# Group norm, single-head spatial self-attention, output projection and residual in fp32

A Trainium2 kernel in raw Bass, and a series of changes to it. Each change is traced through the code, then its result is given.

The kernel first folds the weights into two 512 by 512 products, `g` for query-key and `u` for value-output, and turns the biases into per-channel vectors, `out_bias` within batch 0. It then runs 16 unrolled batches: group norm, a per-key bias, `t = g.T h` plus bias, scores with keys on partitions, softmax over the keys, values, output and the residual add into `xs`. Every operand of the large matmuls is split into an fp32r high and low part, and `three` issues three products into one of seven PSUM banks of `ring`, taken in turn. The scalar engine makes the high parts and the exponentials, the vector engine the low parts, maxima, sums and scaling, gpsimd the reductions across partitions, and the sync queue moves data. Raw semaphores with running counts order all of this, and `bank_free` makes the tensor engine wait until a bank's last reader is done.

## The reference

~~~python
import numpy as np
import jax
import jax.numpy as jnp
def _softmax(x, axis=-1):
    return jax.nn.softmax(x, axis=axis)
def _gelu(x):
    return jax.nn.gelu(x, approximate=True)
def _silu(x):
    return jax.nn.silu(x)
def _sigmoid(x):
    return jax.nn.sigmoid(x)
def _layernorm(x, axis=-1, eps=1e-5):
    m = jnp.mean(x, axis=axis, keepdims=True)
    v = jnp.var(x, axis=axis, keepdims=True)
    return (x - m) / jnp.sqrt(v + eps)
def _scatter_add(tgt, idx, src, axis=0):
    return tgt.at[idx].add(src)
def _segment_sum(src, seg, n):
    return jax.ops.segment_sum(src, seg, n)
kernel_name = 'mk_conv_seq_d1_conv_nchw512_abba49'
def setup_inputs(seed: int = 0):
    np.random.seed(seed)
    _w = jnp.asarray
    def _rec_inputs():
        import jax
        import jax.numpy as jnp
        _gk = jax.random.key(seed)
        x = 7.22e-05 + 1 * jax.random.normal(jax.random.fold_in(_gk, 1), (16, 512, 32, 32), jnp.float32)
        return x
    x = _rec_inputs()
    def _L0_conv_setup():
        import jax, jax.numpy as jnp
        import numpy as np
        import math
        B, C, H, W = (16, 512, 32, 32)
        GROUPS = 32
        EPS = 1e-05
        def group_norm(x, w, b):
            Bx, Cx, Hx, Wx = x.shape
            xg = x.reshape(Bx, GROUPS, Cx // GROUPS, Hx, Wx)
            mean = xg.mean(axis=(2, 3, 4), keepdims=True)
            var = xg.var(axis=(2, 3, 4), keepdims=True)
            xg = (xg - mean) * jax.lax.rsqrt(var + EPS)
            xn = xg.reshape(Bx, Cx, Hx, Wx)
            return xn * w[None, :, None, None] + b[None, :, None, None]
        key = jax.random.key(seed)
        ks = jax.random.split(key, 4)
        x = jax.random.normal(ks[0], (B, C, H, W), dtype=jnp.float32)
        gn_w = jnp.ones((C,), dtype=jnp.float32)
        gn_b = jnp.zeros((C,), dtype=jnp.float32)
        qkv_w = jax.random.normal(ks[1], (3 * C, C), dtype=jnp.float32) * (1.0 / math.sqrt(C))
        qkv_b = jnp.zeros((3 * C,), dtype=jnp.float32)
        out_w = jax.random.normal(ks[2], (C, C), dtype=jnp.float32) * (1.0 / math.sqrt(C))
        out_b = jnp.zeros((C,), dtype=jnp.float32)
        return {'x': x, 'gn_w': gn_w, 'gn_b': gn_b, 'qkv_w': qkv_w, 'qkv_b': qkv_b, 'out_w': out_w, 'out_b': out_b}
    _L0_conv_all = _L0_conv_setup()
    _L0_conv_in = {k: v for k, v in _L0_conv_all.items() if k in ('gn_w', 'gn_b', 'qkv_w', 'qkv_b', 'out_w', 'out_b', )}
    del _L0_conv_all
    return {
        "x": x,
        "L0_conv_gn_w": _L0_conv_in["gn_w"],
        "L0_conv_gn_b": _L0_conv_in["gn_b"],
        "L0_conv_qkv_w": _L0_conv_in["qkv_w"],
        "L0_conv_qkv_b": _L0_conv_in["qkv_b"],
        "L0_conv_out_w": _L0_conv_in["out_w"],
        "L0_conv_out_b": _L0_conv_in["out_b"],
    }
def reference(x, L0_conv_gn_w, L0_conv_gn_b, L0_conv_qkv_w, L0_conv_qkv_b, L0_conv_out_w, L0_conv_out_b):
    import jax
    import jax.numpy as jnp
    def _L0_conv_ref(x, gn_w, gn_b, qkv_w, qkv_b, out_w, out_b):
        import jax, jax.numpy as jnp
        import numpy as np
        import math
        B, C, H, W = (16, 512, 32, 32)
        GROUPS = 32
        EPS = 1e-05
        def group_norm(x, w, b):
            Bx, Cx, Hx, Wx = x.shape
            xg = x.reshape(Bx, GROUPS, Cx // GROUPS, Hx, Wx)
            mean = xg.mean(axis=(2, 3, 4), keepdims=True)
            var = xg.var(axis=(2, 3, 4), keepdims=True)
            xg = (xg - mean) * jax.lax.rsqrt(var + EPS)
            xn = xg.reshape(Bx, Cx, Hx, Wx)
            return xn * w[None, :, None, None] + b[None, :, None, None]
        Bx, Cx, Hx, Wx = x.shape
        N = Hx * Wx
        h = group_norm(x, gn_w, gn_b)
        hf = h.reshape(Bx, Cx, N)
        qkv = jnp.einsum('oc,bcn->bon', qkv_w, hf) + qkv_b[None, :, None]
        q, k, v = jnp.split(qkv, 3, axis=1)
        q = q.transpose(0, 2, 1)
        v = v.transpose(0, 2, 1)
        scale = 1.0 / math.sqrt(Cx)
        attn = jnp.einsum('bnc,bcm->bnm', q, k) * scale
        attn = jax.nn.softmax(attn, axis=-1)
        o = jnp.einsum('bnm,bmc->bnc', attn, v)
        o = o.transpose(0, 2, 1)
        o = jnp.einsum('oc,bcn->bon', out_w, o) + out_b[None, :, None]
        return x + o.reshape(Bx, Cx, Hx, Wx)
    def _gn(v, G=32, eps=1e-5):
        B_, C_, H_, W_ = v.shape
        g = v.reshape(B_, G, C_ // G, H_, W_)
        m = jnp.mean(g, axis=(2, 3, 4), keepdims=True)
        s = jnp.var(g, axis=(2, 3, 4), keepdims=True)
        return ((g - m) / jnp.sqrt(s + eps)).reshape(v.shape)
    def _ln_c(v, eps=1e-6):
        m = jnp.mean(v, axis=1, keepdims=True)
        s = jnp.var(v, axis=1, keepdims=True)
        return (v - m) / jnp.sqrt(s + eps)
    def _ln_t(v, eps=1e-5):
        m = jnp.mean(v, axis=-1, keepdims=True)
        s = jnp.var(v, axis=-1, keepdims=True)
        return (v - m) / jnp.sqrt(s + eps)
    def _to_tokens(v):
        B_, C_, H_, W_ = v.shape
        return v.reshape(B_, C_, H_ * W_).transpose(0, 2, 1)
    def _from_tokens(t, like):
        B_, C_, H_, W_ = like.shape
        return t.transpose(0, 2, 1).reshape(B_, C_, H_, W_)
    x = _L0_conv_ref(x, L0_conv_gn_w, L0_conv_gn_b, L0_conv_qkv_w, L0_conv_qkv_b, L0_conv_out_w, L0_conv_out_b)
    return x
_drawn_inputs = setup_inputs
def setup_inputs(seed=0):
    import zlib
    import numpy as np
    out = dict(_drawn_inputs(seed))
    spreads = {'L0_conv_gn_w': (1.0, 0.6),
     'L0_conv_gn_b': (0.0, 0.1),
     'L0_conv_qkv_b': (0.0, 0.1),
     'L0_conv_out_b': (0.0, 0.1)}
    factors = {}
    for name, (base, spread) in spreads.items():
        noise = np.random.default_rng([zlib.crc32(name.encode()), seed]).standard_normal(out[name].shape)
        drawn = base * np.exp(spread * noise) if base else spread * noise
        out[name] = jnp.asarray(drawn.astype(out[name].dtype))
    for name, factor in factors.items():
        out[name] = (out[name] * factor).astype(out[name].dtype)
    return out
~~~

## The kernel

This version passes the check below.

~~~python
from contextlib import ExitStack
import numpy as np
import concourse.bass as bass
from concourse import mybir
FP32 = mybir.dt.float32
FP32R = mybir.dt.float32r
ALU = mybir.AluOpType
ACT = mybir.ActivationFunctionType
AX = mybir.AxisListType
P = 128
B, C, H, W = 16, 512, 32, 32
N = H * W
GROUPS = 32
EPS = 1e-5
SCALE = 1.0 / float(C) ** 0.5
CT = C // P
MT = N // P
HALF = 512
NB = N // HALF
DMA = 16
T0, S0, S1, V0, A0, UNITS = 0, 8, 16, 24, 32, 40
RING = 7
BQ, BK, BV, GW, GB, BO = (CT * i for i in range(6))
def attention_kernel(nc, x, wq, wk, wv, wo_t, cols, block_avg, ident, out):
    x_v = x.rearrange("b (k p) n -> b p k n", p=P)
    out_v = out.rearrange("b (k p) n -> b p k n", p=P)
    w_v = [[w.rearrange("(k p) n -> p k n", p=P) for w in pair] for pair in ((wk, wq), (wv, wo_t))]
    ctx = ExitStack()
    with ctx:
        def sb(name, shape, dt=FP32):
            return ctx.enter_context(nc.sbuf_tensor(name, shape, dt))
        def sem(name):
            return ctx.enter_context(nc.semaphore(name))
        xs = sb("xs", [P, 2, CT, N])
        h_hi, h_lo = (sb(f"h_{s}", [P, CT, N], FP32R) for s in ("hi", "lo"))
        tv_hi, tv_lo = (sb(f"tv_{s}", [P, CT * N], FP32R) for s in ("hi", "lo"))
        p_hi, p_lo = (sb(f"p_{s}", [P, NB, MT, HALF], FP32R) for s in ("hi", "lo"))
        g_hi, g_lo = (sb(f"g_{s}", [P, CT, C], FP32R) for s in ("hi", "lo"))
        u_hi, u_lo = (sb(f"u_{s}", [P, CT, C], FP32R) for s in ("hi", "lo"))
        stage = sb("stage", [P, MT, HALF])
        run_max, all_max, run_sum, all_sum, inv = (
            sb(n, [P, HALF]) for n in ("run_max", "all_max", "run_sum", "all_sum", "inv"))
        col = sb("col", [P, 6 * CT])
        avg = sb("avg", [P, P])
        eye = sb("eye", [P, 1, P])
        ones = sb("ones", [P, 1])
        stats = sb("stats", [P, CT, NB, 6])
        mv = sb("mv", [P, CT, 2])
        gmean, dmean, spread, veps, rstd, h_scale, shift, h_bias, minus_half = (
            sb(n, [P, CT]) for n in ("gmean", "dmean", "spread", "veps", "rstd", "h_scale", "shift", "h_bias",
                                     "minus_half"))
        key_raw, keybias = sb("key_raw", [P, MT]), sb("keybias", [P, MT])
        t_bias, k_dir, out_bias = (sb(n, [P, CT]) for n in ("t_bias", "k_dir", "out_bias"))
        bb, bb_sum, bqk = sb("bb", [P, CT]), sb("bb_sum", [P, 1]), sb("bqk", [P, 1])
        ring = ctx.enter_context(nc.psum_tensor("ring", [P, RING, HALF], FP32))
        small = ctx.enter_context(nc.psum_tensor("small", [P, HALF], FP32))
        ps_mean, ps_var, ps_ob = (small[:, c:c + CT] for c in (16, 24, 48))
        ps_kd, ps_tb = (ring[:, 6, c:c + CT] for c in (32, 40))
        t_hi, t_lo = (t[:, :].rearrange("p (k n) -> p k n", k=CT) for t in (tv_hi, tv_lo))
        v_hi, v_lo = (t[:, :].rearrange("p (m c) -> p m c", m=MT) for t in (tv_hi, tv_lo))
        raw = [xs[:, 1, :, :].rearrange("p k n -> p (k n)").rearrange("p (k n) -> p k n", k=MT), stage]
        w_hi, w_lo = ([t[:, w, :, :] for w in range(2)] for t in (p_hi, p_lo))
        weighted = [run_max, all_max, run_sum]
        chunk = all_sum
        later_full = stage[:, :, :].rearrange("p m n -> p (m n)").rearrange("p (k n) -> p k n", k=CT)
        def h_full(b):
            return later_full if b else xs[:, 1, :, :]
        def bank(u):
            return ring[:, (u + 1) % RING, :]
        s_col = sem("cols_loaded")
        s_avg, s_eye = sem("avg_loaded"), sem("eye_loaded")
        s_w = [[sem(f"weights{w}_loaded{k}") for k in range(CT)] for w in range(2)]
        s_x = [sem(f"x_loaded{k}") for k in range(CT)]
        s_stored = [sem(f"stored{k}") for k in range(CT)]
        s_ones, s_half = sem("ones_set"), sem("minus_half_set")
        s_whi = [sem(f"weights{w}_hi_done") for w in range(2)]
        s_wlo = [sem(f"weights{w}_lo_done") for w in range(2)]
        s_weighted = [sem(f"rows_weighted{v}") for v in range(3)]
        s_chunk = [None] + [sem(f"chunk_weighted{v}") for v in (1, 2)]
        s_prod = [sem(f"product{w}_done") for w in range(2)]
        s_prod_hi = [sem(f"product{w}_hi_done") for w in range(2)]
        s_prod_lo = [sem(f"product{w}_lo_done") for w in range(2)]
        s_bb, s_bqk = sem("bias_dot_step"), sem("bias_dot_done")
        s_vec, s_vec_sb = sem("weight_vector_done"), sem("weight_vectors_copied")
        s_unit = sem("unit_done")
        s_stats, s_aggr = sem("stats_done"), sem("channel_stats_done")
        s_mean, s_var = sem("group_mean_done"), sem("group_var_done")
        s_norm, s_rstd = sem("norm_step"), sem("rstd_done")
        s_hf, s_hhi, s_hlo = sem("h_full_done"), sem("h_hi_done"), sem("h_lo_done")
        s_dot, s_dotall = sem("key_dot_step"), sem("key_dot_all")
        s_kstep, s_kb = sem("keybias_step"), sem("keybias_done")
        s_thi, s_tlo = sem("t_hi_done"), sem("t_lo_done")
        s_vhi, s_vlo = sem("v_hi_done"), sem("v_lo_done")
        s_copied = sem("scores_copied")
        s_rmax, s_allmax = sem("max_step"), sem("max_all")
        s_sub, s_exp = sem("max_subtracted"), sem("exp_done")
        s_phi, s_plo = sem("p_hi_done"), sem("p_lo_done")
        s_rsum = [sem(f"sum_step{nb}") for nb in range(NB)]
        s_allsum, s_inv = sem("sum_all"), sem("inverse_done")
        s_scaled, s_result = sem("output_scaled"), sem("result_done")
        s_carrier = sem("wait_carrier")
        NORM = 8
        def lone_wait(eng, which, count):
            eng.wait_ge(which, count)
            eng.sem_inc(s_carrier, 1)
        block = ctx.enter_context(nc.Block())
        @block.sync
        def _(sp):
            for k in range(CT):
                for side in range(2):
                    sp.dma_start(raw[0][:, 2 * k + side, :], w_v[0][side][:, k, :]).then_inc(s_w[0][k], DMA)
                if k == 0:
                    sp.dma_start(col[:, :], cols).then_inc(s_col, DMA)
            for k in range(CT):
                sp.dma_start(xs[:, 0, k, :], x_v[0, :, k, :]).then_inc(s_x[k], DMA)
            sp.dma_start(avg[:, :], block_avg).then_inc(s_avg, DMA)
            for k in range(CT):
                for side in range(2):
                    sp.dma_start(raw[1][:, 2 * k + side, :], w_v[1][side][:, k, :]).then_inc(s_w[1][k], DMA)
            sp.dma_start(eye[:, 0, :], ident).then_inc(s_eye, DMA)
            sp.wait_ge(s_kb, 1)
            for k in range(CT):
                sp.dma_start(xs[:, 1, k, :], x_v[1, :, k, :]).then_inc(s_x[k], DMA)
            for b in range(B):
                par = b % 2
                for nb in range(NB):
                    for c in range(CT):
                        here = slice(nb * HALF, (nb + 1) * HALF)
                        sp.wait_ge(s_result, b * 8 + nb * CT + c + 1)
                        sp.dma_start(out_v[b, :, c, here], xs[:, par, c, here]).then_inc(s_stored[c], DMA)
                if b + 2 < B:
                    for k in range(CT):
                        sp.wait_ge(s_stored[k], (b + 1) * NB * DMA)
                        sp.dma_start(xs[:, par, k, :], x_v[b + 2, :, k, :]).then_inc(s_x[k], DMA)
            for k in range(CT):
                sp.wait_ge(s_stored[k], B * NB * DMA)
        @block.tensor
        def _(pe):
            def three(ps_out, st_hi, st_lo, m_hi, m_lo, first, last):
                nc.tensor.matmul(ps_out, st_hi, m_hi, start=first, stop=False)
                nc.tensor.matmul(ps_out, st_hi, m_lo, start=False, stop=False)
                return nc.tensor.matmul(ps_out, st_lo, m_hi, start=False, stop=last)
            def bank_free(u):
                b, j = divmod(u - RING, UNITS)
                if b < 0:
                    if u - RING < -CT:
                        pe.wait_ge(s_prod_lo[0], u + 2)
                    else:
                        pe.wait_ge(s_prod_lo[1], u - RING + CT + 1)
                elif j < S0:
                    pe.wait_ge(s_tlo, b * 8 + j + 1)
                elif j < V0:
                    pe.wait_ge(s_copied, b * 16 + j - S0 + 1)
                elif j < A0:
                    pe.wait_ge(s_vlo, b * 8 + j - V0 + 1)
                else:
                    pe.wait_ge(s_result, b * 8 + j - A0 + 1)
            def weight_vector(v, dst):
                pe.wait_ge(s_weighted[v], CT)
                for i in range(CT):
                    a = nc.tensor.matmul(dst[:, i:i + 1], weighted[v][:, i * P:(i + 1) * P], ones[:, :],
                                         start=True, stop=True)
                a.then_inc(s_vec, 1)
            def group_mean(n):
                pe.wait_ge(s_aggr, n * CT + CT)
                nc.tensor.matmul(ps_mean, avg[:, :], mv[:, :, 0], start=True, stop=True).then_inc(s_mean, 1)
            def group_var(n):
                pe.wait_ge(s_norm, n * NORM + 4)
                nc.tensor.matmul(ps_var, avg[:, :], spread[:, :], start=True, stop=True).then_inc(s_var, 1)
            for k in range(CT):
                pe.wait_ge(s_wlo[0], k + 1)
                for i in range(CT):
                    cs = slice(i * P, (i + 1) * P)
                    a = three(ring[:, i, :], w_hi[0][:, 2 * k, cs], w_lo[0][:, 2 * k, cs],
                              w_hi[0][:, 2 * k + 1, :], w_lo[0][:, 2 * k + 1, :], k == 0, k == CT - 1)
                    if k == CT - 1:
                        a.then_inc(s_prod[0], 1)
            pe.wait_ge(s_avg, DMA)
            group_mean(0)
            pe.wait_ge(s_ones, 1)
            weight_vector(0, ps_kd)
            weight_vector(1, ps_tb)
            group_var(0)
            pe.wait_ge(s_wlo[1], CT)
            for i in range(CT):
                cs = slice(i * P, (i + 1) * P)
                if i == 2:
                    pe.wait_ge(s_vec_sb, 2)
                if i == CT - 1:
                    pe.wait_ge(s_prod_lo[0], 1)
                for k in range(CT):
                    a = three(bank(i - CT), w_hi[1][:, 2 * k, cs], w_lo[1][:, 2 * k, cs],
                              w_hi[1][:, 2 * k + 1, :], w_lo[1][:, 2 * k + 1, :], k == 0, k == CT - 1)
                a.then_inc(s_prod[1], 1)
            def t_units(b):
                for j in range(NB * CT):
                    half, i = j // CT, j % CT
                    u = b * UNITS + T0 + j
                    here, cs = slice(half * HALF, (half + 1) * HALF), slice(i * P, (i + 1) * P)
                    bank_free(u)
                    if b == 0 and j == 0:
                        pe.wait_ge(s_prod_lo[0], CT)
                    for k in range(CT):
                        if j == 0:
                            pe.wait_ge(s_hlo, b * CT + k + 1)
                        a = three(bank(u), g_hi[:, k, cs], g_lo[:, k, cs], h_hi[:, k, here], h_lo[:, k, here],
                                  k == 0, k == CT - 1)
                    a.then_inc(s_unit, 1)
            def score_units(b, nb):
                here = slice(nb * HALF, (nb + 1) * HALF)
                for m in range(MT):
                    u = b * UNITS + (S0, S1)[nb] + m
                    ms = slice(m * P, (m + 1) * P)
                    bank_free(u)
                    if nb == 0 and m in (0, CT):
                        pe.wait_ge(s_tlo, b * 8 + m + CT)
                    if nb == 1 and b + 1 < B and m == 4:
                        group_mean(b + 1)
                    for k in range(CT):
                        a = three(bank(u), t_hi[:, k, ms], t_lo[:, k, ms], h_hi[:, k, here], h_lo[:, k, here],
                                  k == 0, k == CT - 1)
                    a.then_inc(s_unit, 1)
            def v_units(b):
                for m in range(MT):
                    u = b * UNITS + V0 + m
                    ms = slice(m * P, (m + 1) * P)
                    bank_free(u)
                    if b == 0 and m == 0:
                        pe.wait_ge(s_prod_lo[1], CT)
                    if b + 1 < B and m == 3:
                        group_var(b + 1)
                    for k in range(CT):
                        a = three(bank(u), h_hi[:, k, ms], h_lo[:, k, ms], u_hi[:, k, :], u_lo[:, k, :],
                                  k == 0, k == CT - 1)
                    a.then_inc(s_unit, 1)
            def output_units(b, nb):
                for c in range(CT):
                    u = b * UNITS + A0 + nb * CT + c
                    cs = slice(c * P, (c + 1) * P)
                    bank_free(u)
                    for m in range(MT):
                        if c == 0:
                            if nb == 0:
                                pe.wait_ge(s_vlo, b * 8 + m + 1)
                            pe.wait_ge(s_plo, b * 16 + nb * MT + m + 1)
                        a = three(bank(u), v_hi[:, m, cs], v_lo[:, m, cs], p_hi[:, nb, m, :], p_lo[:, nb, m, :],
                                  m == 0, m == MT - 1)
                    a.then_inc(s_unit, 1)
            for b in range(B):
                t_units(b)
                if b == 0:
                    weight_vector(2, ps_ob)
                score_units(b, 0)
                score_units(b, 1)
                v_units(b)
                output_units(b, 0)
                output_units(b, 1)
        @block.scalar
        def _(act):
            def weight_part(w, k):
                act.wait_ge(s_w[w][k], 2 * DMA)
                nc.scalar.activation(w_hi[w][:, 2 * k:2 * k + 2, :], raw[w][:, 2 * k:2 * k + 2, :],
                                     ACT.Copy).then_inc(s_whi[w], 1)
            def product_part(w, i, dst, src):
                act.wait_ge(s_prod[w], i + 1)
                nc.scalar.activation(dst[:, i, :], src, ACT.Identity).then_inc(s_prod_hi[w], 1)
            def h_part(n, k):
                nc.scalar.activation(h_hi[:, k, :], xs[:, n % 2, k, :], ACT.Identity, bias=h_bias[:, k:k + 1],
                                     scale=h_scale[:, k:k + 1]).then_inc(s_hhi, 1)
            def full_part(n, k):
                nc.scalar.activation(h_full(n)[:, k, :], xs[:, n % 2, k, :], ACT.Identity, bias=h_bias[:, k:k + 1],
                                     scale=h_scale[:, k:k + 1]).then_inc(s_hf, 1)
            for k in range(CT):
                weight_part(0, k)
            for k in range(CT):
                weight_part(1, k)
            for i in range(CT):
                product_part(0, i, g_hi, ring[:, i, :])
            act.wait_ge(s_norm, NORM)
            for k in range(CT):
                if k == 0:
                    act.wait_ge(s_wlo[0], CT)
                    act.wait_ge(s_weighted[0], CT)
                    act.wait_ge(s_weighted[1], CT)
                full_part(0, k)
                h_part(0, k)
            for i in range(CT):
                product_part(1, i, u_hi, bank(i - CT))
            act.wait_ge(s_vec_sb, 2)
            def copy_scores(b, nb, m):
                u = b * UNITS + (S0, S1)[nb] + m
                act.wait_ge(s_unit, u + 1)
                if nb == 1:
                    act.wait_ge(s_plo, b * 16 + max(m, 1) + 1)
                elif m == 0:
                    act.wait_ge(s_kb, b + 1)
                    if b == 0:
                        act.wait_ge(s_weighted[2], CT)
                nc.scalar.activation(stage[:, m, :], bank(u), ACT.Identity,
                                     bias=keybias[:, m:m + 1]).then_inc(s_copied, 1)
            def exponential(b, nb, m):
                act.wait_ge(s_sub, b * 16 + nb * MT + m + 1)
                nc.scalar.activation(stage[:, m, :], stage[:, m, :], ACT.Exp, scale=SCALE).then_inc(s_exp, 1)
            def p_part(b, nb, m):
                act.wait_ge(s_exp, b * 16 + nb * MT + m + 1)
                nc.scalar.activation(p_hi[:, nb, m, :], stage[:, m, :], ACT.Copy).then_inc(s_phi, 1)
            def v_part(b, m):
                u = b * UNITS + V0 + m
                act.wait_ge(s_unit, u + 1)
                nc.scalar.activation(v_hi[:, m, :], bank(u), ACT.Identity).then_inc(s_vhi, 1)
            for b in range(B):
                for j in range(NB * CT):
                    half, i = j // CT, j % CT
                    u = b * UNITS + T0 + j
                    act.wait_ge(s_unit, u + 1)
                    nc.scalar.activation(t_hi[:, i, half * HALF:(half + 1) * HALF], bank(u), ACT.Identity,
                                         bias=t_bias[:, i:i + 1]).then_inc(s_thi, 1)
                for m in range(MT):
                    copy_scores(b, 0, m)
                for m in range(MT):
                    exponential(b, 0, m)
                    p_part(b, 0, m)
                    if m >= 2:
                        copy_scores(b, 1, m - 2)
                copy_scores(b, 1, MT - 2)
                copy_scores(b, 1, MT - 1)
                v_part(b, 0)
                v_part(b, 1)
                for m in range(MT):
                    exponential(b, 1, m)
                    if m + 2 < MT:
                        v_part(b, m + 2)
                    p_part(b, 1, m)
                if b + 1 < B:
                    act.wait_ge(s_norm, (b + 1) * NORM + NORM)
                    for k in range(CT):
                        h_part(b + 1, k)
                    act.wait_ge(s_rsum[1], (b + 1) * 3)
                    act.wait_ge(s_plo, (b + 1) * 16)
                    for k in range(CT):
                        full_part(b + 1, k)
        @block.gpsimd
        def _(pool):
            nc.gpsimd.memset(minus_half[:, :], -0.5).then_inc(s_half, 1)
            pool.wait_ge(s_half, 1)
            pool.wait_ge(s_bb, 2)
            nc.gpsimd.partition_all_reduce(bqk[:, :], bb_sum[:, :], P, bass.bass_isa.ReduceOp.add).then_inc(s_bqk, 1)
            def weighted_rows(v, w, side, bias, k):
                pool.wait_ge(s_w[w][k], 2 * DMA)
                rows, by = raw[w][:, 2 * k + side, :], col[:, bias + k:bias + k + 1].to_broadcast([P, C])
                if k == 0:
                    nc.gpsimd.tensor_tensor(weighted[v][:, :], rows, by, ALU.mult).then_inc(s_weighted[v], 1)
                else:
                    pool.wait_ge(s_weighted[v], k)
                    nc.gpsimd.tensor_tensor(chunk[:, :], rows, by, ALU.mult).then_inc(s_chunk[v], 1)
                    pool.wait_ge(s_chunk[v], k)
                    nc.gpsimd.tensor_tensor(weighted[v][:, :], weighted[v][:, :], chunk[:, :],
                                            ALU.add).then_inc(s_weighted[v], 1)
            def inverse_deviation(n):
                pool.wait_ge(s_norm, n * NORM + 5)
                nc.gpsimd.tensor_tensor(rstd[:, :], veps[:, :], minus_half[:, :], ALU.pow).then_inc(s_rstd, 1)
            pool.wait_ge(s_col, DMA)
            for k in range(CT):
                weighted_rows(1, 0, 1, BK, k)
            inverse_deviation(0)
            for k in range(CT):
                weighted_rows(2, 1, 1, BV, k)
            def key_dot_all(b):
                lone_wait(pool, s_dot, (b + 1) * CT)
                nc.gpsimd.partition_all_reduce(h_full(b)[:, 1, :], h_full(b)[:, 0, :], P,
                                               bass.bass_isa.ReduceOp.add).then_inc(s_dotall, 1)
            def max_all(b, nb):
                lone_wait(pool, s_rmax, b * 14 + (nb + 1) * 7)
                nc.gpsimd.partition_all_reduce(all_max[:, :], run_max[:, :], P,
                                               bass.bass_isa.ReduceOp.max).then_inc(s_allmax, 1)
            def sum_all(b, nb):
                lone_wait(pool, s_rsum[nb], (b + 1) * (7, 3)[nb])
                nc.gpsimd.partition_all_reduce(all_sum[:, :], run_sum[:, :], P,
                                               bass.bass_isa.ReduceOp.add).then_inc(s_allsum, 1)
            key_dot_all(0)
            for b in range(B):
                max_all(b, 0)
                max_all(b, 1)
                sum_all(b, 0)
                if b + 1 < B:
                    inverse_deviation(b + 1)
                pool.wait_ge(s_inv, b * 2 + 1)
                sum_all(b, 1)
                if b + 1 < B:
                    key_dot_all(b + 1)
        @block.vector
        def _(dve):
            nc.vector.memset(ones[:, :], 1.0).then_inc(s_ones, 1)
            dve.wait_ge(s_col, DMA)
            nc.vector.tensor_tensor(bb[:, :], col[:, BQ:BQ + CT], col[:, BK:BK + CT], ALU.mult).then_inc(s_bb, 1)
            dve.wait_ge(s_bb, 1)
            nc.vector.tensor_reduce(bb_sum[:, :], bb[:, :], AX.X, ALU.add).then_inc(s_bb, 1)
            def weight_rest(w, k):
                dve.wait_ge(s_whi[w], k + 1)
                here = slice(2 * k, 2 * k + 2)
                nc.vector.tensor_tensor(w_lo[w][:, here, :], raw[w][:, here, :], w_hi[w][:, here, :].bitcast(FP32),
                                        ALU.subtract).then_inc(s_wlo[w], 1)
            def weighted_rows(k):
                rows, by = raw[0][:, 2 * k, :], col[:, BQ + k:BQ + k + 1]
                if k == 0:
                    a = nc.vector.tensor_scalar(weighted[0][:, :], rows, by, None, ALU.mult)
                else:
                    dve.wait_ge(s_weighted[0], k)
                    a = nc.vector.scalar_tensor_tensor(weighted[0][:, :], rows, by, weighted[0][:, :], ALU.mult,
                                                       ALU.add)
                a.then_inc(s_weighted[0], 1)
            def product_rest(w, i, dst_lo, dst_hi, src):
                dve.wait_ge(s_prod_hi[w], i + 1)
                nc.vector.tensor_tensor(dst_lo[:, i, :], src, dst_hi[:, i, :].bitcast(FP32),
                                        ALU.subtract).then_inc(s_prod_lo[w], 1)
            def stats_part(n, q):
                k, half = q // NB, q % NB
                if half == 0:
                    dve.wait_ge(s_x[k], (n + 1) * DMA)
                nc.vector.bn_stats(stats[:, k, half, :],
                                   xs[:, n % 2, k, half * HALF:(half + 1) * HALF]).then_inc(s_stats, 1)
            def stats_close(n):
                lone_wait(dve, s_stats, (n + 1) * (CT * NB))
                for k in range(CT):
                    nc.vector.bn_aggr(mv[:, k, :], stats[:, k, :, :].rearrange("p s e -> p (s e)")).then_inc(s_aggr, 1)
            def about_mean(n):
                at = n * NORM
                dve.wait_ge(s_mean, n + 1)
                nc.vector.tensor_copy(gmean[:, :], ps_mean).then_inc(s_norm, 1)
                nc.vector.tensor_tensor(dmean[:, :], ps_mean, mv[:, :, 0], ALU.subtract).then_inc(s_norm, 1)
                dve.wait_ge(s_norm, at + 2)
                nc.vector.tensor_tensor(shift[:, :], dmean[:, :], dmean[:, :], ALU.mult).then_inc(s_norm, 1)
                dve.wait_ge(s_norm, at + 3)
                nc.vector.tensor_tensor(spread[:, :], shift[:, :], mv[:, :, 1], ALU.add).then_inc(s_norm, 1)
            def variance(n):
                dve.wait_ge(s_var, n + 1)
                nc.vector.tensor_scalar(veps[:, :], ps_var, EPS, None, ALU.add).then_inc(s_norm, 1)
            def affine(n):
                dve.wait_ge(s_rstd, n + 1)
                nc.vector.tensor_tensor(h_scale[:, :], rstd[:, :], col[:, GW:GW + CT], ALU.mult).then_inc(s_norm, 1)
                dve.wait_ge(s_norm, n * NORM + 6)
                nc.vector.tensor_tensor(shift[:, :], h_scale[:, :], gmean[:, :], ALU.mult).then_inc(s_norm, 1)
                dve.wait_ge(s_norm, n * NORM + 7)
                nc.vector.tensor_tensor(h_bias[:, :], col[:, GB:GB + CT], shift[:, :], ALU.subtract).then_inc(s_norm, 1)
            def h_rest(n, k):
                dve.wait_ge(s_hf, n * CT + k + 1)
                dve.wait_ge(s_hhi, n * CT + k + 1)
                nc.vector.tensor_tensor(h_lo[:, k, :], h_full(n)[:, k, :], h_hi[:, k, :].bitcast(FP32),
                                        ALU.subtract).then_inc(s_hlo, 1)
            def key_dot(n, k):
                acc = h_full(n)[:, 0, :]
                if k == 0:
                    a = nc.vector.tensor_scalar(acc, acc, k_dir[:, 0:1], None, ALU.mult)
                else:
                    dve.wait_ge(s_dot, n * CT + k)
                    a = nc.vector.scalar_tensor_tensor(acc, h_full(n)[:, k, :], k_dir[:, k:k + 1], acc, ALU.mult,
                                                       ALU.add)
                a.then_inc(s_dot, 1)
            def key_bias(n):
                own = h_full(n)[:, 2, :].rearrange("p (m q) -> p m q", m=MT)
                dve.wait_ge(s_dotall, n + 1)
                nc.vector.tensor_tensor(own, h_full(n)[:, 1, :].rearrange("p (m q) -> p m q", m=MT),
                                        eye[:, :, :].to_broadcast([P, MT, P]), ALU.mult).then_inc(s_kstep, 1)
                dve.wait_ge(s_kstep, n * 2 + 1)
                nc.vector.tensor_reduce(key_raw[:, :], own, AX.X, ALU.add).then_inc(s_kstep, 1)
                dve.wait_ge(s_kstep, n * 2 + 2)
                nc.vector.tensor_scalar(keybias[:, :], key_raw[:, :], bqk[:, :], None, ALU.add).then_inc(s_kb, 1)
            for k in range(CT):
                weight_rest(0, k)
                weighted_rows(k)
            for q in range(CT * NB):
                stats_part(0, q)
            stats_close(0)
            weight_rest(1, 0)
            about_mean(0)
            weight_rest(1, 1)
            variance(0)
            weight_rest(1, 2)
            affine(0)
            weight_rest(1, 3)
            dve.wait_ge(s_vec, 2)
            nc.vector.tensor_copy(k_dir[:, :], ps_kd).then_inc(s_vec_sb, 1)
            nc.vector.tensor_copy(t_bias[:, :], ps_tb).then_inc(s_vec_sb, 1)
            for i in range(CT):
                product_rest(0, i, g_lo, g_hi, ring[:, i, :])
            for k in range(CT):
                h_rest(0, k)
            dve.wait_ge(s_vec_sb, 2)
            for i in range(CT):
                product_rest(1, i, u_lo, u_hi, bank(i - CT))
                key_dot(0, i)
            dve.wait_ge(s_eye, DMA)
            dve.wait_ge(s_bqk, 1)
            def t_rest(b, j):
                half, i = j // CT, j % CT
                here = slice(half * HALF, (half + 1) * HALF)
                dve.wait_ge(s_thi, b * 8 + j + 1)
                nc.vector.scalar_tensor_tensor(t_lo[:, i, here], bank(b * UNITS + T0 + j), t_bias[:, i:i + 1],
                                               t_hi[:, i, here].bitcast(FP32), ALU.add,
                                               ALU.subtract).then_inc(s_tlo, 1)
            def v_rest(b, m):
                dve.wait_ge(s_vhi, b * 8 + m + 1)
                nc.vector.tensor_tensor(v_lo[:, m, :], bank(b * UNITS + V0 + m), v_hi[:, m, :].bitcast(FP32),
                                        ALU.subtract).then_inc(s_vlo, 1)
            def max_step(b, nb, m):
                dve.wait_ge(s_copied, b * 16 + nb * MT + m + 1)
                so_far = stage[:, 0, :]
                if m > 1:
                    dve.wait_ge(s_rmax, b * 14 + nb * 7 + m - 1)
                    so_far = run_max[:, :]
                nc.vector.tensor_tensor(run_max[:, :], so_far, stage[:, m, :], ALU.max).then_inc(s_rmax, 1)
            def subtract_max(b, nb, m):
                if m == 0:
                    dve.wait_ge(s_allmax, b * 2 + nb + 1)
                nc.vector.tensor_tensor(stage[:, m, :], stage[:, m, :], all_max[:, :], ALU.subtract).then_inc(s_sub, 1)
            def sum_step(b, m):
                dve.wait_ge(s_exp, b * 16 + m + 1)
                so_far = stage[:, 0, :]
                if m > 1:
                    dve.wait_ge(s_rsum[0], b * 7 + m - 1)
                    so_far = run_sum[:, :]
                nc.vector.tensor_tensor(run_sum[:, :], so_far, stage[:, m, :], ALU.add).then_inc(s_rsum[0], 1)
            def sum_tree(b):
                dve.wait_ge(s_plo, (b + 1) * 16)
                nc.vector.tensor_tensor(stage[:, 0:4, :], stage[:, 0:4, :], stage[:, 4:8, :],
                                        ALU.add).then_inc(s_rsum[1], 1)
                dve.wait_ge(s_rsum[1], b * 3 + 1)
                nc.vector.tensor_tensor(stage[:, 0:2, :], stage[:, 0:2, :], stage[:, 2:4, :],
                                        ALU.add).then_inc(s_rsum[1], 1)
                dve.wait_ge(s_rsum[1], b * 3 + 2)
                dve.wait_ge(s_allsum, b * 2 + 1)
                nc.vector.tensor_tensor(run_sum[:, :], stage[:, 0, :], stage[:, 1, :], ALU.add).then_inc(s_rsum[1], 1)
            def p_rest(b, nb, m):
                dve.wait_ge(s_phi, b * 16 + nb * MT + m + 1)
                nc.vector.tensor_tensor(p_lo[:, nb, m, :], stage[:, m, :], p_hi[:, nb, m, :].bitcast(FP32),
                                        ALU.subtract).then_inc(s_plo, 1)
            def inverse(b, nb):
                dve.wait_ge(s_allsum, b * 2 + nb + 1)
                nc.vector.reciprocal(inv[:, :], all_sum[:, :]).then_inc(s_inv, 1)
            def scale_output(b, nb, c):
                at = bank(b * UNITS + A0 + nb * CT + c)
                dve.wait_ge(s_inv, b * 2 + nb + 1)
                dve.wait_ge(s_unit, b * UNITS + A0 + nb * CT + c + 1)
                nc.vector.tensor_tensor(at, at, inv[:, :], ALU.mult).then_inc(s_scaled, 1)
            def add_input(b, nb, c):
                at = bank(b * UNITS + A0 + nb * CT + c)
                dve.wait_ge(s_scaled, b * 8 + CT * nb + c + 1)
                here = xs[:, b % 2, c, nb * HALF:(nb + 1) * HALF]
                nc.vector.scalar_tensor_tensor(here, at, out_bias[:, c:c + 1], here, ALU.add,
                                               ALU.add).then_inc(s_result, 1)
            for b in range(B):
                more = b + 1 < B
                for j in range(NB * CT):
                    if b > 0 and j == 0:
                        scale_output(b - 1, 1, 3)
                        add_input(b - 1, 1, 3)
                    t_rest(b, j)
                    if j == 1:
                        key_bias(b)
                if b == 0:
                    dve.wait_ge(s_vec, 3)
                    nc.vector.tensor_tensor(out_bias[:, :], ps_ob, col[:, BO:BO + CT], ALU.add).then_inc(s_vec_sb, 1)
                for m in range(1, MT):
                    max_step(b, 0, m)
                    if more and m < MT - 1:
                        stats_part(b + 1, m - 1)
                if more:
                    stats_part(b + 1, 6)
                    stats_part(b + 1, 7)
                    stats_close(b + 1)
                for m in range(MT):
                    subtract_max(b, 0, m)
                    if m >= 2:
                        sum_step(b, m - 1)
                    if m >= 1:
                        p_rest(b, 0, m - 1)
                    if m >= 4:
                        max_step(b, 1, m - 3)
                    if more and m == 5:
                        about_mean(b + 1)
                sum_step(b, MT - 1)
                p_rest(b, 0, MT - 1)
                for m in range(MT - 3, MT):
                    max_step(b, 1, m)
                v_rest(b, 0)
                v_rest(b, 1)
                for m in range(MT):
                    subtract_max(b, 1, m)
                    if m >= 1:
                        p_rest(b, 1, m - 1)
                    if m + 2 < MT:
                        v_rest(b, m + 2)
                    if more and m == 2:
                        variance(b + 1)
                    if more and m == 6:
                        affine(b + 1)
                p_rest(b, 1, MT - 1)
                inverse(b, 0)
                sum_tree(b)
                if b == 0:
                    dve.wait_ge(s_vec_sb, 3)
                for c in range(CT):
                    scale_output(b, 0, c)
                    if more:
                        h_rest(b + 1, c)
                    add_input(b, 0, c)
                    if more and c >= 1:
                        key_dot(b + 1, c - 1)
                if more:
                    key_dot(b + 1, 3)
                inverse(b, 1)
                for c in range(CT if not more else CT - 1):
                    scale_output(b, 1, c)
                    add_input(b, 1, c)
def kernel(x, L0_conv_gn_w, L0_conv_gn_b, L0_conv_qkv_w, L0_conv_qkv_b, L0_conv_out_w, L0_conv_out_b):
    import concourse.bacc as bacc
    from concourse.bass_utils import run_bass_kernel_spmd
    rows = np.concatenate([np.asarray(a).reshape(-1, P) for a in
                           (L0_conv_qkv_b, L0_conv_gn_w, L0_conv_gn_b, L0_conv_out_b)])
    arrays = {
        "x_in": np.ascontiguousarray(x).reshape(B, C, N),
        "wq": np.ascontiguousarray(L0_conv_qkv_w[0:C]),
        "wk": np.ascontiguousarray(L0_conv_qkv_w[C:2 * C]),
        "wv": np.ascontiguousarray(L0_conv_qkv_w[2 * C:3 * C]),
        "wo_t": np.ascontiguousarray(np.asarray(L0_conv_out_w).T),
        "cols": np.ascontiguousarray(rows.T),
        "block_avg": np.kron(np.eye(P * GROUPS // C), np.full((C // GROUPS,) * 2, GROUPS / C)).astype(np.float32),
        "ident": np.eye(P, dtype=np.float32),
    }
    nc = bacc.Bacc("TRN2", target_bir_lowering=False, num_devices=1, dynamic_dma_scratch_size=1024)
    ins = [nc.dram_tensor(n, a.shape, mybir.dt.from_np(a.dtype), kind="ExternalInput").ap() for n, a in arrays.items()]
    out = nc.dram_tensor("out", (B, C, N), FP32, kind="ExternalOutput").ap()
    attention_kernel(nc, *ins, out)
    r = run_bass_kernel_spmd(nc, [arrays], core_ids=[0])
    return r.results[0]["out"].reshape(B, C, H, W)
~~~

## The check

Each version is built for the chip and then run in the instruction-level simulator with its race detector on. The run must end, and the outputs must be finite and agree with the reference within bounds. A version can fail by a data race (a PSUM bank conflict among them), a semaphore race, a deadlock, NaN or inf, wrong values, a read of memory that it has not written, or a refusal by the build. The simulator fills memory that was never written with NaN and refuses most reads of bytes that still belong to an earlier tile.

## Change 1, to the kernel above

~~~diff
--- before.py
+++ after.py
@@ -597,8 +597,6 @@
                 p_rest(b, 1, MT - 1)
                 inverse(b, 0)
                 sum_tree(b)
-                if b == 0:
-                    dve.wait_ge(s_vec_sb, 3)
                 for c in range(CT):
                     scale_output(b, 0, c)
                     if more:
~~~

The change removes the vector engine's batch-0 wait for `s_vec_sb` to reach 3, which stood between `sum_tree(0)` and the first `scale_output` and `add_input`. Two things are to be checked: whether the write of `out_bias` is still ordered before `add_input` reads it as a scalar, and whether the waits on `s_vec_sb` that remain cover every other reader of `k_dir` and `t_bias`.

`out_bias` is written once, on the vector queue in batch 0 behind the eight `t_rest` calls, and only `add_input` on the same queue reads it. `add_input(0, 0, 0)` opens with `dve.wait_ge(s_scaled, b * 8 + CT * nb + c + 1)`, that is `s_scaled >= 1`. Only `scale_output` raises `s_scaled`, and the first one is queued behind the `out_bias` write and fourteen `max_step` calls. The Trainium skill's VectorE page states that a semaphore, or one intervening DVE op, removes the stale scalar read. Both stand here, so the read sees the finished write.

`s_vec_sb` gets three increments from that strict FIFO queue, in the order `k_dir`, `t_bias`, `out_bias`, so a count of 2 covers both copies. `key_dot` and `t_rest` read them behind `dve.wait_ge(s_vec_sb, 2)`; the scalar engine uses `t_bias` behind `act.wait_ge(s_vec_sb, 2)`. The tensor engine waits for 2 at `i == 2`, before it reuses `bank(-2)`, which is `ring[:, 6, :]`. Neither vector is written again, so every reader stays covered.

Verdict: it passes the check.

Result: the version passed the check.

## Change 2, to the kernel above

~~~diff
--- before.py
+++ after.py
@@ -46,6 +46,13 @@
         ones = sb("ones", [P, 1])
         stats = sb("stats", [P, CT, NB, 6])
         mv = sb("mv", [P, CT, 2])
+        of_group = sb("of_group", [GROUPS, C // GROUPS * NB * 6])
+        group_mv, group_veps, group_rstd = (sb(n, [GROUPS, k]) for n, k in
+                                            (("group_mv", 2), ("group_veps", 1), ("group_rstd", 1)))
+        group_pair = sb("group_pair", [GROUPS, C // GROUPS, 2])
+        pair = sb("pair", [P, CT, 2])
+        stats_d = nc.dram_tensor("stats_d", (C, NB * 6), FP32).ap()
+        pair_d = nc.dram_tensor("pair_d", (C, 2), FP32).ap()
         gmean, dmean, spread, veps, rstd, h_scale, shift, h_bias, minus_half = (
             sb(n, [P, CT]) for n in ("gmean", "dmean", "spread", "veps", "rstd", "h_scale", "shift", "h_bias",
                                      "minus_half"))
@@ -54,8 +61,7 @@
         bb, bb_sum, bqk = sb("bb", [P, CT]), sb("bb_sum", [P, 1]), sb("bqk", [P, 1])
         ring = ctx.enter_context(nc.psum_tensor("ring", [P, RING, HALF], FP32))
         small = ctx.enter_context(nc.psum_tensor("small", [P, HALF], FP32))
-        ps_mean, ps_var, ps_ob = (small[:, c:c + CT] for c in (16, 24, 48))
-        ps_kd, ps_tb = (ring[:, 6, c:c + CT] for c in (32, 40))
+        ps_mean, ps_var, ps_kd, ps_tb, ps_ob = (small[:, c:c + CT] for c in (16, 24, 32, 40, 48))
         t_hi, t_lo = (t[:, :].rearrange("p (k n) -> p k n", k=CT) for t in (tv_hi, tv_lo))
         v_hi, v_lo = (t[:, :].rearrange("p (m c) -> p m c", m=MT) for t in (tv_hi, tv_lo))
         raw = [xs[:, 1, :, :].rearrange("p k n -> p (k n)").rearrange("p (k n) -> p k n", k=MT), stage]
~~~

The change declares group-statistics buffers in SBUF and DRAM that nothing yet uses, and moves `ps_kd` and `ps_tb` from bank 6 of `ring` into `small`. Two things are to be checked: whether the added SBUF tensors fit beside the existing ones in each partition, and whether `weight_vector`'s writes into `small` are ordered against `about_mean(0)`'s reads of `ps_mean` in that bank.

The existing tensors take 224,860 bytes of a partition: 98,304 for `xs`, the `h` pair and the `tv` pair, 65,536 for the `p` pair, 49,152 for `g`, `u` and `stage`, 10,240 for the five row buffers and 1,628 for the rest. The new ones add 768 for `of_group`, 128 for `group_pair`, 32 for `pair` and 16 for the other three. With `dynamic_dma_scratch_size=1024` the sum is 226,828 of 229,376, so they fit.

On the tensor queue `group_mean(0)` raises `s_mean`; `weight_vector(0, ps_kd)` and `weight_vector(1, ps_tb)` follow, waiting only for `s_ones` and `s_weighted`. Their matmuls now write columns 32 to 35 and 40 to 43 of `small`. `about_mean(0)` waits for `s_mean >= 1` and copies `ps_mean`, columns 16 to 19 of that 2 KiB bank, into `gmean`.

The first tensor wait on `s_norm` is in `group_var(0)`, behind both calls. Nothing orders their writes against the `gmean` read, and the Trainium skill's PSUM page counts that as a bank collision, disjoint columns included. It is a data race.

Verdict: it fails with a data race.

Result: the version failed with a data race.

~~~text
PsumBankConflict: PSUM bank conflict (core 0): DVE READ(small) and the earlier PE WRITE(small) both use PSUM bank 7, partitions 0-31, and nothing orders them: the earlier instruction is PE instruction #53 and engine DVE is only synchronized with PE instructions through #49. Two engines may not access one 2048-byte PSUM bank within the same 32-partition quadrant at the same time, reads included and whether or not their bytes overlap (here partitions 0-127 on PE and 0-127 on DVE): the bank is one single-ported RAM per partition and the hardware does not arbitrate. On trn2 the NEFF runs to completion and NRT reports TRAINIUM_NC_ERROR_TYPE_PSUM_COLLISION (NRT_EXEC_COMPLETED_WITH_ERR, code 1004), a colliding read can return corrupted data and a colliding Activation or DVE write is mostly dropped; measured for every pairing of a PE write, an Activation read or write and a DVE read or write in one block, clean across quadrants and across banks. Order the two with a semaphore wait, or put them on different banks. (neuron-cc's scheduler fences such pairs, in a pass concourse does not run; Tile serializes the accesses to each PSUM bank.)
[cut]
~~~

## Change 3, on top of change 1

~~~diff
--- before.py
+++ after.py
@@ -97,7 +97,9 @@
         s_phi, s_plo = sem("p_hi_done"), sem("p_lo_done")
         s_rsum = [sem(f"sum_step{nb}") for nb in range(NB)]
         s_allsum, s_inv = sem("sum_all"), sem("inverse_done")
-        s_scaled, s_result = sem("output_scaled"), sem("result_done")
+        s_shifted = sem("input_shifted")
+        s_sent = [sem(f"shifted_input_stored{k}") for k in range(CT)]
+        s_result = sem("result_done")
         s_carrier = sem("wait_carrier")
         NORM = 8
         def lone_wait(eng, which, count):
@@ -123,11 +125,9 @@
                 sp.dma_start(xs[:, 1, k, :], x_v[1, :, k, :]).then_inc(s_x[k], DMA)
             for b in range(B):
                 par = b % 2
-                for nb in range(NB):
-                    for c in range(CT):
-                        here = slice(nb * HALF, (nb + 1) * HALF)
-                        sp.wait_ge(s_result, b * 8 + nb * CT + c + 1)
-                        sp.dma_start(out_v[b, :, c, here], xs[:, par, c, here]).then_inc(s_stored[c], DMA)
+                for k in range(CT):
+                    sp.wait_ge(s_shifted, b * CT + k + 1)
+                    sp.dma_start(out_v[b, :, k, :], xs[:, par, k, :]).then_inc(s_sent[k], DMA)
                 if b + 2 < B:
                     for k in range(CT):
                         sp.wait_ge(s_stored[k], (b + 1) * NB * DMA)
@@ -308,6 +308,11 @@
                 u = b * UNITS + V0 + m
                 act.wait_ge(s_unit, u + 1)
                 nc.scalar.activation(v_hi[:, m, :], bank(u), ACT.Identity).then_inc(s_vhi, 1)
+            def shift_input(b, k):
+                if b == 0 and k == 0:
+                    act.wait_ge(s_vec_sb, 3)
+                here = xs[:, b % 2, k, :]
+                nc.scalar.activation(here, here, ACT.Identity, bias=out_bias[:, k:k + 1]).then_inc(s_shifted, 1)
             for b in range(B):
                 for j in range(NB * CT):
                     half, i = j // CT, j % CT
@@ -317,6 +322,8 @@
                                          bias=t_bias[:, i:i + 1]).then_inc(s_thi, 1)
                 for m in range(MT):
                     copy_scores(b, 0, m)
+                    if m < CT:
+                        shift_input(b, m)
                 for m in range(MT):
                     exponential(b, 0, m)
                     p_part(b, 0, m)
@@ -377,6 +384,13 @@
                 lone_wait(pool, s_rsum[nb], (b + 1) * (7, 3)[nb])
                 nc.gpsimd.partition_all_reduce(all_sum[:, :], run_sum[:, :], P,
                                                bass.bass_isa.ReduceOp.add).then_inc(s_allsum, 1)
+            def add_output(b, nb, c):
+                here = slice(nb * HALF, (nb + 1) * HALF)
+                if nb == 0:
+                    pool.wait_ge(s_sent[c], (b + 1) * DMA)
+                pool.wait_ge(s_result, b * 8 + nb * CT + c + 1)
+                nc.gpsimd.dma_start(out_v[b, :, c, here], xs[:, b % 2, c, here],
+                                    accum_op=ALU.add).then_inc(s_stored[c], DMA)
             key_dot_all(0)
             for b in range(B):
                 max_all(b, 0)
@@ -386,8 +400,12 @@
                     inverse_deviation(b + 1)
                 pool.wait_ge(s_inv, b * 2 + 1)
                 sum_all(b, 1)
+                for c in range(CT):
+                    add_output(b, 0, c)
                 if b + 1 < B:
                     key_dot_all(b + 1)
+                for c in range(CT):
+                    add_output(b, 1, c)
         @block.vector
         def _(dve):
             nc.vector.memset(ones[:, :], 1.0).then_inc(s_ones, 1)
@@ -536,24 +554,21 @@
                                         ALU.subtract).then_inc(s_plo, 1)
             def inverse(b, nb):
                 dve.wait_ge(s_allsum, b * 2 + nb + 1)
+                if b + nb > 0:
+                    dve.wait_ge(s_result, b * 8 + nb * CT)
                 nc.vector.reciprocal(inv[:, :], all_sum[:, :]).then_inc(s_inv, 1)
             def scale_output(b, nb, c):
-                at = bank(b * UNITS + A0 + nb * CT + c)
                 dve.wait_ge(s_inv, b * 2 + nb + 1)
+                if nb == 0:
+                    dve.wait_ge(s_sent[c], (b + 1) * DMA)
                 dve.wait_ge(s_unit, b * UNITS + A0 + nb * CT + c + 1)
-                nc.vector.tensor_tensor(at, at, inv[:, :], ALU.mult).then_inc(s_scaled, 1)
-            def add_input(b, nb, c):
-                at = bank(b * UNITS + A0 + nb * CT + c)
-                dve.wait_ge(s_scaled, b * 8 + CT * nb + c + 1)
-                here = xs[:, b % 2, c, nb * HALF:(nb + 1) * HALF]
-                nc.vector.scalar_tensor_tensor(here, at, out_bias[:, c:c + 1], here, ALU.add,
-                                               ALU.add).then_inc(s_result, 1)
+                nc.vector.tensor_tensor(xs[:, b % 2, c, nb * HALF:(nb + 1) * HALF],
+                                        bank(b * UNITS + A0 + nb * CT + c), inv[:, :], ALU.mult).then_inc(s_result, 1)
             for b in range(B):
                 more = b + 1 < B
                 for j in range(NB * CT):
                     if b > 0 and j == 0:
                         scale_output(b - 1, 1, 3)
-                        add_input(b - 1, 1, 3)
                     t_rest(b, j)
                     if j == 1:
                         key_bias(b)
@@ -601,7 +616,6 @@
                     scale_output(b, 0, c)
                     if more:
                         h_rest(b + 1, c)
-                    add_input(b, 0, c)
                     if more and c >= 1:
                         key_dot(b + 1, c - 1)
                 if more:
@@ -609,7 +623,6 @@
                 inverse(b, 1)
                 for c in range(CT if not more else CT - 1):
                     scale_output(b, 1, c)
-                    add_input(b, 1, c)
 def kernel(x, L0_conv_gn_w, L0_conv_gn_b, L0_conv_qkv_w, L0_conv_qkv_b, L0_conv_out_w, L0_conv_out_b):
     import concourse.bacc as bacc
     from concourse.bass_utils import run_bass_kernel_spmd
~~~

The change stores the input plus `out_bias` to `out` first, then adds the scaled attention output with accumulating DMAs from the gpsimd queue, replacing `add_input`. Two things are to be checked: whether each `add_output` starts only after the shifted store of the same bytes has landed, and whether `shift_input`, `scale_output` and the reload overwrite `xs` only after every earlier reader of it has finished.

The shifted store of chunk `k` covers all of `out_v[b, :, k, :]` and adds 16 to `s_sent[k]` per batch. `add_output(b, 0, c)` waits for `(b + 1) * DMA` there, and `add_output(b, 1, c)` is queued behind that wait. Batch `b + 1`'s store cannot fill the count: it needs `shift_input(b + 1, k)`, behind score units, and unit 6 of that batch already waits for `s_result` at `b * 8 + 8`, which `scale_output` raises only after `s_sent`. The halves touch different columns, so every accumulate meets landed bytes.

`shift_input` follows `s_unit` waits for the batch; its unit 0 needed all four `s_hlo`, and `h_rest` waited for `s_hf` and `s_hhi`, so those reads of `xs` are done. The `bn_stats` reads precede the awaited `s_norm`. `scale_output` overwrites `xs` after `s_sent`, when the store has finished. The reload waits for `s_stored[k]` at `(b + 1) * NB * DMA`, both accumulates of 16. The next batch's stores stand behind that wait on the sync queue, so its accumulates cannot supply the count.

Verdict: it passes the check.

Result: the version passed the check.
